# A change to a kernel

A Trainium2 kernel in raw Bass for eight cores. Each change is traced through the code before it is run; then its result is given, and at the end why.

## The inputs

From the reference program:

~~~python
kernel_name = 'mk_adaln_d1_jaxref_2048_7e5292'
~~~

The reference program's inputs, by name, type and shape, before any split over the cores:

~~~text
L0_attn_x: float32 [8, 2048, 2048]
L0_attn_Wq: float32 [2048, 2048]
L0_attn_Wk: float32 [2048, 512]
L0_attn_Wv: float32 [2048, 512]
L0_attn_Wo: float32 [2048, 2048]
L0_ffn_gate_w: float32 [2048, 6144]
L0_ffn_up_w: float32 [2048, 6144]
L0_ffn_down_w: float32 [6144, 2048]
L0_ffn_gate_scale: float32 [6144]
L0_ffn_up_scale: float32 [6144]
L0_ffn_down_scale: float32 [2048]
L0_c: float32 [8, 2048]
L0_wmod: float32 [2048, 12288]
~~~

## The kernel

This version passes the check below. Parts that the changes do not touch are left out, as marked.

~~~python
import math
from contextlib import ExitStack
import numpy as np
import concourse.bass as bass
import concourse.mybir as mybir
from concourse.bass_utils import run_bass_kernel_spmd
F32 = mybir.dt.float32
BF16 = mybir.dt.bfloat16
F8 = mybir.dt.float8e4
AF = mybir.ActivationFunctionType
ALU = mybir.AluOpType
AX = mybir.AxisListType
D = 2048
T = 2048
NK = 16
H, HK, HD = 16, 4, 128
I = 6144
NM = 48
EPS = 1e-5
QSCALE = 1.0 / math.sqrt(HD)
BIG = 1e30
SA, CA, GA_, SB, CB, GB_ = range(6)
_CACHE = {}
MODS = [(v, s) for s in range(4) for v in (SB, CB)]
MOD_STEP = [0, 1, 2, 3, 4, 5, 7, 8]
WB_SEQ = [["wv"] + [("m",) + MODS[i] for i in range(6)] + ["wq2"]
          + [("m", GA_, s) for s in range(4)],
          ["wk", "wq1"] + [("m",) + MODS[i] for i in (6, 7)] + ["wq3"]]
def attention_plan():
    plan = [[] for _ in range(262)]
    def put(tiles, first, slots):
        n = 16 * len(tiles)
        for i in range(n):
            sl = plan[first + i * slots // n]
            tile, kc = tiles[i // 16], i % 16
            if sl and sl[-1][0] == tile:
                sl[-1][2] = kc + 1
            else:
                sl.append([tile, kc, kc + 1])
    for j in range(15):
        tiles = [("q", j + 1, r) for r in range(4)]
        if j in MOD_STEP:
            tiles.append(("m",) + MODS[MOD_STEP.index(j)])
        if j == 12:
            tiles.insert(2, ("m", GA_, 0))
        if j == 13:
            tiles.insert(1, ("m", GA_, 1))
        if j == 14:
            tiles.insert(0, ("m", GA_, 2))
        put(tiles, 16 * j, 16)
    put([("m", GA_, 3)] + [("wo", t) for t in range(4)], 240, 20)
    return plan
PLAN = attention_plan()
def dense_order():
    order = [("m", CA, s) for s in range(4)]
    order += [("v", tc) for tc in range(8)]
    order += [("k", tt, kh) for tt in range(2) for kh in range(4)]
    order += [("v", tc) for tc in range(8, 16)]
    for i in range(8):
        order += [("k", 2 + i // 4, i % 4), ("sa", i)]
    order += [("b", 0), ("b", 1)]
    order += [("q", 0, r) for r in range(4)]
    for sl in PLAN:
        order += [tile for tile, lo, hi in sl if hi == 16]
    order += [("wo", t) for t in range(4, 64)]
    return order
ORDER = dense_order()
IDX = {key: i for i, key in enumerate(ORDER)}
LN1 = ([(b, dc) for s in range(4) for b in range(2) for dc in range(4 * s, 4 * s + 4)]
       + [(b, dc) for b in (2, 3) for dc in range(16)])
LN2_WO = {w0 + i: (16 * b + 2 * i, 16 * b + 2 * i + 2)
          for b, w0 in enumerate((19, 35, 51)) for i in range(8)}
LN2_FF = {2 + i: (48 + 2 * i, 50 + 2 * i) for i in range(8)}
FF_MOD = {52: 0, 62: 1, 72: 2, 82: 3}
DN_LAG = [6 * tc // 8 for tc in range(8)]
NSL = 262
def pos(b):
    return (b + 2) % 4
def key_blocks(qc):
    return min(qc + 1, 5)
def build():
    nc = bass.Bass("TRN2", target_bir_lowering=False)
    stack = ExitStack()
    def dram(name, shape, dtype, kind):
        return nc.dram_tensor(name, shape, dtype, kind=kind).ap()
# ... lines 86 to 90 left out
    wmod = dram("wmod", [D, 6 * D], F32, "ExternalInput")
# ... lines 92 to 98 left out
    mask = dram("mask", [128, 2, 128], F32, "ExternalInput")
# ... lines 100 to 102 left out
    BASE, LIMIT = 16640, 229344
    def sb(name, shape, dtype, off):
        size = int(np.prod(shape[1:])) * mybir.dt.size(dtype)
        assert off % 32 == 0 and off + size <= LIMIT, (name, off, size)
        return nc.alloc_sbuf_tensor_at(name, shape, dtype, offset=off)
    O_S = BASE
    id_bf = sb("id_bf", [128, 128], BF16, O_S)
    s_mask = sb("s_mask", [128, 2, 128], BF16, O_S + 256)
# ... lines 111 to 114 left out
    modc = sb("modc", [128, 4, 16], F32, O_S + 2048)
# ... lines 116 to 124 left out
    bias = sb("bias", [128, 2, 4], F32, O_S + 4256)
    O_C = O_S + 4608
    csib = sb("csib", [128, 16, 128], BF16, O_C)
    wot = sb("wot", [128, 2, 512], F32, O_C)
    O_H = O_C + 4096
    h = sb("h", [128, 4, 16, 512], BF16, O_H)
    wos = sb("wos", [128, 4, 16, 512], BF16, O_H)
    fuse = sb("fuse", [128, NM, 1024], BF16, O_H)
    O_A = O_H + 65536
    at = sb("at", [128, 4, 16, 512], BF16, O_A)
    O_K = O_A + 65536
    kv_at = [(O_A + 16384 * pos(0) + 12288, O_A + 16384 * pos(1) + 12288),
             (O_A + 16384 * pos(2) + 12288, O_A + 16384 * pos(3) + 12288),
             (O_K, O_K + 4096), (O_K + 8192, O_K + 12288)]
    k_fm = [sb("k_fm%d" % g, [128, T], BF16, kv_at[g][0]) for g in range(4)]
    v_tm = [sb("v_tm%d" % g, [128, 16, 128], BF16, kv_at[g][1]) for g in range(4)]
    gu8 = sb("gu8", [128, 2, 2, 16, 512], F8, O_A + 32768)
    ga_b = sb("ga_b", [128, D], F32, O_K)
    gb_b = sb("gb_b", [128, D], F32, O_K)
    ds_b = sb("ds_b", [128, 4, 512], F32, O_K + 8192)
    yx = sb("yx", [128, 2, 512], F32, O_K + 8192)
    yt = sb("yt", [128, 2, 512], F32, O_K + 12288)
    O_B = O_K + 16384
    wb = sb("wb", [128, 2, 16, 512], BF16, O_B)
    x1c = [sb("x1c%d" % i, [128, D], F32, off) for i, off in
           enumerate((O_B + 16384, O_B + 24576, O_K + 8192))]
    ws = sb("ws", [128, 16, 512], BF16, O_B + 16384)
    O_Q = O_B + 32768
    q_fm = sb("q_fm", [128, 2, 4, 512], BF16, O_Q)
    s_p = sb("s_p", [128, 3, 640], BF16, O_Q + 8192)
    s_pt = sb("s_pt", [128, 2, 5, 4, 128], BF16, O_Q + 12032)
    h2st = sb("h2st", [128, 3, 512], BF16, O_Q + 16384)
    sy = sb("sy", [128, 2, 512], BF16, O_Q + 19456)
    h2b = [sb("h2b0", [128, 16, 512], BF16, O_B),
           sb("h2b1", [128, 16, 512], BF16, O_Q)]
    wa = [sb("wa0", [128, 16, 512], BF16, O_Q),
          sb("wa1", [128, 16, 512], BF16, O_H + 49152)]
    sah = sb("sah", [128, 2, 16, 256], BF16, O_Q)
    xs = [sb("xs%d" % i, [128, D], F32, O_A + 16384 * i + 4096) for i in range(2)]
    wq0 = [sb("wq0%d" % i, [128, 8, 512], BF16, O_A + 16384 * i + 4096)
           for i in range(2)]
    xh_at = [O_A + 16384 * (2 + i // 3) + 4096 * (i % 3) for i in range(6)]
    xh_at += [O_A, O_A + 16384]
    xh1 = [sb("xh1%d" % i, [128, D], BF16, xh_at[i]) for i in range(8)]
    sarep = sb("sarep", [128, 16, 128], BF16, O_A + 32768 + 4096)
    xh2 = [sb("xh2%d" % b, [128, 4, D], BF16, off) for b, off in
           enumerate((O_Q, O_A + 32768, O_A + 49152, O_A))]
# ... lines 172 to 176 left out
    PSf = nc.alloc_psum_tensor("PSf", [128, 4096], F32)
    def bank(i, w=512):
        return PSf[:, 512 * i:512 * i + w]
    def sem(name):
        return stack.enter_context(nc.semaphore(name))
    d_c = sem("d_c")
    d_k = sem("d_k")
    d_x = [sem("d_x%d" % i) for i in range(2)]
    d_wa = [sem("d_wa%d" % i) for i in range(2)]
    d_sah = [sem("d_sah%d" % i) for i in range(2)]
    d_wq0 = sem("d_wq0")
    d_wb = [sem("d_wb%d" % i) for i in range(2)]
    d_wo = [sem("d_wo%d" % i) for i in range(4)]
    d_ws = sem("d_ws")
    d_xr = [sem("d_xr%d" % i) for i in range(3)]
# ... lines 192 to 206 left out
    ln_mm = sem("ln_mm")
    ln_ea = sem("ln_ea")
    ln_ed = sem("ln_ed")
    l2_mm = sem("l2_mm")
    l2_ev = sem("l2_ev")
    mod_c = sem("mod_c")
    sa_rep = sem("sa_rep")
    bias_c = sem("bias_c")
    hs_a = sem("hs_a")
    hs_d = sem("hs_d")
    hs_p = sem("hs_p")
    kb_d = sem("kb_d")
    kb_p = sem("kb_p")
    dt_mm = sem("dt_mm")
    dt_fr = [sem("dt_fr%d" % i) for i in range(2)]
    at_qk = sem("at_qk")
    at_mx = sem("at_mx")
# ... lines 224 to 241 left out
    dn_y = sem("dn_y")
    def slab(w, c0, n=512):
        return w[:, c0:c0 + n].rearrange("(c p) n -> p c n", p=128)
    def done(*tile):
        return IDX[tile] + 1
    def landed(*what):
        key = what[0] if len(what) == 1 else what
        for slot in range(2):
            if key in WB_SEQ[slot]:
                return slot, 16 * (WB_SEQ[slot].index(key) + 1)
    def x1_landed(e):
        e.wait_ge(d_x1[0], 96)
        e.wait_ge(d_x1[1], 80)
        e.wait_ge(d_x1[2], 80)
    def sync_program(e):
# ... lines 257 to 263 left out
        def load_x(tc):
            e.dma_start(x1c[tc % 3][:, :], xin[tc * 128:(tc + 1) * 128, :]
                        ).then_inc(d_xr[tc % 3], 16)
        def store_h2(i):
            e.wait_ge(l2_ev, i + 1)
            i -= 32
            e.dma_start(h2s[:, i // 16, i % 16, :],
                        h2st[:, i % 3, :]).then_inc(d_hs[i % 3], 16)
        e.wait_ge(dt_mm, done("q", 15, 3))
        load_x(0)
        load_x(1)
# ... lines 275 to 305 left out
            def load_yx(t):
                g = 32 * f + t
                s, tok = t // 8, f * 1024 + t % 8 * 128
                if g >= 2:
                    e.wait_ge(dn_y, g - 1)
                e.dma_start(yx[:, g % 2, :],
                            x1s[tok:tok + 128, s * 512:(s + 1) * 512]
                            ).then_inc(d_yx[g % 2], 16)
# ... lines 314 to 321 left out
                if t + 2 < 32:
                    load_yx(t + 2)
        e.wait_ge(d_y[0], 512)
        e.wait_ge(d_y[1], 512)
    def gpsimd_program(e):
        e.dma_start(id_bf[:, :], ident).then_inc(d_k, 16)
        e.dma_start(s_mask[:, :, :], mask).then_inc(d_k, 16)
        def load_ca(s):
            if s >= 2:
                e.wait_ge(dt_mm, done("m", CA, s - 2))
            e.dma_start(wa[s % 2][:, :, :], slab(wmod, CA * D + s * 512)
                        ).then_inc(d_wa[s % 2], 16)
        def load_sa(i):
            if i < 2:
                e.wait_ge(dt_mm, done("m", CA, 2))
            else:
                e.wait_ge(dt_mm, done("sa", i - 2))
            e.dma_start(sah[:, i % 2, :, :], slab(wmod, SA * D + i * 256, 256)
                        ).then_inc(d_sah[i % 2], 16)
        def load_wb(slot, w, c0):
            e.dma_start(wb[:, slot, :, :], slab(w, c0)).then_inc(d_wb[slot], 16)
        def load_mod(v, s):
            load_wb(landed("m", v, s)[0], wmod, v * D + s * 512)
        load_ca(0)
        load_ca(1)
        load_wb(0, wv, 0)
        load_ca(2)
        load_ca(3)
        load_wb(1, wk, 0)
        for i in range(6):
            load_sa(i)
        e.wait_ge(ln_xh, 16)
        for i in range(2):
            e.dma_start(wq0[i][:, :, :], wq[1024 * i:1024 * (i + 1), 0:512]
                        .rearrange("(c p) n -> p c n", p=128)).then_inc(d_wq0, 16)
        load_sa(6)
        load_sa(7)
        e.wait_ge(bias_c, 2)
        load_mod(*MODS[0])
        load_wb(1, wq, 512)
        for b in range(1, 4):
            for dc in range(16):
                e.tensor_scalar(h[:, b, dc, :], h[:, b, dc, :],
                                modc[:, 0, dc:dc + 1], None, ALU.add
                                ).then_inc(hs_p, 1)
            e.tensor_scalar(k_fm[b][:, :], k_fm[b][:, :], bias[:, 1, b:b + 1], None,
                            ALU.add).then_inc(kb_p, 1)
        for i in range(1, 3):
            e.wait_ge(dt_mm, done("m", *MODS[i - 1]))
            load_mod(*MODS[i])
        for i in range(3, 6):
            e.wait_ge(dt_mm, done("m", *MODS[i - 1]))
            load_mod(*MODS[i])
        e.wait_ge(dt_mm, done("m", *MODS[5]))
        load_wb(0, wq, 1024)
        e.wait_ge(dt_mm, done("q", 7, 3))
        load_mod(*MODS[6])
        e.wait_ge(dt_mm, done("m", *MODS[6]))
        load_mod(*MODS[7])
        e.wait_ge(dt_mm, done("m", *MODS[7]))
        load_wb(1, wq, 1536)
        for s in range(4):
            if s == 0:
                e.wait_ge(dt_mm, done("q", 11, 3))
            else:
                e.wait_ge(dt_mm, done("m", GA_, s - 1))
            load_mod(GA_, s)
            e.wait_ge(dt_mm, done("q", 12 + s, 3))
            e.dma_start(wos[:, s, :, :], slab(wo, s * 512)).then_inc(d_wo[s], 16)
        def load_gu(n):
            p = n % 12
            e.dma_start(gu8[:, n % 2, 0, :, :], slab(gw, p * 512)).then_inc(
                d_gu[n % 2], 16)
            e.dma_start(gu8[:, n % 2, 1, :, :], slab(uw, p * 512)).then_inc(
                d_gu[n % 2], 16)
        def load_d8(n):
            s, pc = n % 24 // 6, n % 6
            o = n - 8
            if o >= 0:
                if o % 6 == 5:
                    e.wait_ge(dn_mm, 8 * (o // 6 + 1))
                else:
                    e.wait_ge(dn_pc, 5 * (o // 6) + o % 6 + 1)
            e.dma_start(d8[n % 8][:, :, :],
                        dw[pc * 1024:(pc + 1) * 1024, s * 512:(s + 1) * 512]
                        .rearrange("(c p) n -> p c n", p=128)).then_inc(
                            d_d8[n % 8], 16)
        def load_gb(s):
            e.dma_start(ws[:, :, :], slab(wmod, GB_ * D + s * 512)).then_inc(d_ws, 16)
        e.wait_ge(l2_mm, 32)
        load_gu(0)
# ... lines 413 to 440 left out
    def tensor_program(e):
        def four(dst, chunks, dc):
            for c in range(4):
                mm = e.transpose(dst.bitcast(BF16)[:, c * 128:(c + 1) * 128],
                                 chunks[c][:, dc * 128:(dc + 1) * 128], id_bf[:, :])
            return mm
        def ln1_tile(L):
            b, dc = LN1[L]
            if dc == 0:
                e.wait_ge(ln_xh, 4 * (b + 1))
            if L >= 4:
                e.wait_ge(ln_ea if L % 2 == 0 else ln_ed, L // 2 - 1)
            k = b % 2 * 4
            four(bank(L % 4), xh1[k:k + 4], dc).then_inc(ln_mm, 1)
        def ln2_tile(i, base):
            b, dc = i // 16, i % 16
            if dc == 0:
                e.wait_ge(ln_xh, 20 + 4 * b)
            if i >= 4:
                e.wait_ge(l2_ev, i - 3)
            four(bank(base + i % 4), [xh2[b][:, c, :] for c in range(4)], dc
                 ).then_inc(l2_mm, 1)
        def dense(tile, lo=0, hi=16):
            t = IDX[tile]
            out = bank(6 + t % 2)
            if lo == 0 and t >= 2:
                e.wait_ge(dt_fr[t % 2], t // 2)
            if tile[0] == "m" and tile[1] == CA:
                s = tile[2]
                e.wait_ge(d_wa[s % 2], 16 * (s // 2 + 1))
                for kc in range(16):
                    mm = e.matmul(out, csib[:, kc, :], wa[s % 2][:, kc, :],
                                  start=(kc == 0), stop=(kc == 15))
            elif tile[0] == "m":
                slot, count = landed(*tile)
                if lo == 0:
                    e.wait_ge(d_wb[slot], count)
                for kc in range(lo, hi):
                    mm = e.matmul(out, csib[:, kc, :], wb[:, slot, kc, :],
                                  start=(kc == 0), stop=(kc == 15))
            elif tile[0] == "sa":
# ... lines 482 to 487 left out
            elif tile[0] == "b":
                for kc in range(16):
                    mm = e.matmul(out, sarep[:, kc, :], wb[:, tile[1], kc, :],
                                  start=(kc == 0), stop=(kc == 15))
            elif tile[0] == "v":
                tc = tile[1]
                if tc == 0:
                    e.wait_ge(d_wb[0], 16)
                if tc % 4 == 0:
                    e.wait_ge(ln_ea, 8 * max(tc // 4 + 1, 2))
                    e.wait_ge(ln_ed, 8 * max(tc // 4 + 1, 2))
                for kc in range(16):
                    mm = e.matmul(out, h[:, tc // 4, kc,
                                         tc % 4 * 128:(tc % 4 + 1) * 128],
                                  wb[:, 0, kc, :],
                                  start=(kc == 0), stop=(kc == 15))
            elif tile[0] == "k":
                tt, kh = tile[1:]
                if tile == ("k", 0, 0):
                    e.wait_ge(d_wb[1], 16)
# ... lines 508 to 511 left out
            elif tile[0] == "q":
                j, r = tile[1:]
                g, tt = j // 4, j % 4
                if lo == 0 and r == 0:
                    if j == 0:
                        e.wait_ge(d_wq0, 32)
                        e.wait_ge(hs_a, 8)
                        e.wait_ge(hs_d, 8)
                    elif g == 0:
                        e.wait_ge(hs_p, 16 * tt)
                    elif tt == 0:
                        slot, count = landed("wq%d" % g)
                        e.wait_ge(d_wb[slot], count)
                for kc in range(lo, hi):
                    w = wq0[kc // 8][:, kc % 8, :] if g == 0 else wb[:, g % 2, kc, :]
                    mm = e.matmul(out, w[:, r * 128:(r + 1) * 128], h[:, tt, kc, :],
                                  start=(kc == 0), stop=(kc == 15))
            else:
# ... lines 530 to 534 left out
                for kc in range(lo, hi):
                    mm = e.matmul(out, at[:, pos(tc // 4), kc,
                                          tc % 4 * 128:(tc % 4 + 1) * 128],
                                  wos[:, s, kc, :],
                                  start=(kc == 0), stop=(kc == 15))
            if hi == 16:
                mm.then_inc(dt_mm, 1)
        e.wait_ge(d_k, 32)
        e.wait_ge(c_rep, 1)
        for s in range(4):
            dense(("m", CA, s))
            for L in range(8 * s, 8 * s + 8):
                ln1_tile(L)
        for tc in range(8):
            dense(("v", tc))
        for i in range(8):
            dense(("k", i // 4, i % 4))
            ln1_tile(32 + 2 * i)
            ln1_tile(33 + 2 * i)
        for tc in range(8, 12):
            dense(("v", tc))
            for L in range(16 + 4 * tc, 20 + 4 * tc):
                ln1_tile(L)
        for tc in range(12, 16):
            dense(("v", tc))
        for i in range(8):
            dense(("k", 2 + i // 4, i % 4))
            dense(("sa", i))
        e.wait_ge(sa_rep, 1)
        for i in range(2):
            dense(("b", i))
        for r in range(4):
            dense(("q", 0, r))
        for m in range(NSL):
            todo = PLAN[m]
            if m < 256:
                j, r = m // 16, m % 4
                g, qc = j // 4, m // 4 % 16
                if m % 16 < 4:
                    q = IDX["q", j, r]
                    e.wait_ge(dt_fr[q % 2], q // 2 + 1)
                if m == 0:
                    e.wait_ge(kb_d, 1)
                    e.wait_ge(ln_ea, 32)
                    e.wait_ge(ln_ed, 32)
                elif m % 64 == 0:
                    e.wait_ge(kb_p, g)
                if m >= 2:
                    e.wait_ge(at_ex, m - 1)
                nb = key_blocks(qc)
                c0 = qc - nb + 1
                o = m % 2 * 1024
                ql = q_fm[:, j % 2, r, qc % 4 * 128:(qc % 4 + 1) * 128]
# ... lines 588 to 603 left out
            if 2 <= m < 258:
# ... lines 605 to 609 left out
                for b in range(nb):
                    mm = e.transpose(
                        bank(4).bitcast(BF16)[:, b * 128:(b + 1) * 128],
                        s_p[:, it % 3, b * 128:(b + 1) * 128], id_bf[:, :])
                mm.then_inc(at_tr, 1)
            for part in todo[1:]:
                dense(*part)
            if m >= 6 and (m - 6) % 4 == 0 and m - 6 < 256:
                k = (m - 6) // 4
                g, qc = k // 16, k % 16
                nb = key_blocks(qc)
                e.wait_ge(at_te, 4 * (k + 1))
                if k >= 1:
                    e.wait_ge(at_ae, k)
                for b in range(nb):
                    mm = e.matmul(
                        bank(5), v_tm[g][:, qc - nb + 1 + b, :],
                        s_pt[:, k % 2, b, :, :].rearrange("p a b -> p (a b)"),
                        start=(b == 0), stop=(b == nb - 1))
                mm.then_inc(at_av, 1)
        for w in range(4, 64):
            dense(("wo", w))
            if w in LN2_WO:
                for i in range(*LN2_WO[w]):
                    ln2_tile(i, 0)
        for f in range(2):
            for u in range(96):
# ... lines 637 to 648 left out
                for kc in range(16):
                    mm = e.matmul(bank(g % 2 * 2),
                                  gu8[:, p % 2, 0, kc, mi * 128:(mi + 1) * 128],
                                  h2b[tt][:, kc, :],
                                  start=(kc == 0), stop=(kc == 15))
                mm.then_inc(gg_mm, 1)
                if g >= 2:
                    e.wait_ge(gu_fu, g - 1)
                for kc in range(16):
                    mm = e.matmul(bank(g % 2 * 2 + 1),
                                  gu8[:, p % 2, 1, kc, mi * 128:(mi + 1) * 128],
                                  h2b[tt][:, kc, :],
                                  start=(kc == 0), stop=(kc == 15))
                mm.then_inc(gu_mm, 1)
                if f == 0 and u in LN2_FF:
                    for i in range(*LN2_FF[u]):
# ... lines 665 to 668 left out
                if f == 0 and u in FF_MOD:
# ... lines 670 to 673 left out
                    for kc in range(16):
                        mm = e.matmul(bank(4 + s), csib[:, kc, :], ws[:, kc, :],
                                      start=(kc == 0), stop=(kc == 15))
                    mm.then_inc(gb_mm, 1)
            for rnd in range(24 + DN_LAG[7]):
                for tc in range(8):
# ... lines 680 to 698 left out
                    if pc == 5:
                        mm.then_inc(dn_mm, 1)
                    elif tc == 7:
                        mm.then_inc(dn_pc, 1)
    def vector_program(e):
        own = [0]
        def mark(ins):
            own[0] += 1
            ins.then_inc(dv, 1)
        def settle():
            e.wait_ge(dv, own[0])
        def spread(n):
            settle()
            mark(e.bn_aggr(mv[:, n, :], bn[:, n % 2, :]))
            settle()
            e.tensor_scalar(vare[:, n:n + 1], mv[:, n, 1:2], EPS, None,
                            ALU.add).then_inc(ln_var, 1)
        def stats(n, tile):
            for i in range(4):
                mark(e.bn_stats(bn[:, n % 2, 6 * i:6 * i + 6],
                                tile[:, 512 * i:512 * (i + 1)]))
            spread(n)
        def inverse(n):
            e.wait_ge(ln_sd, n + 1)
            mark(e.reciprocal(rstd[:, n:n + 1], sd[:, n:n + 1]))
            settle()
        def ln1_chunk(n):
            if n < 16:
                e.wait_ge(d_x[n % 2], 16 * (n // 2 + 1))
                stats(n, xs[n % 2])
        def ln1_normal(n):
            inverse(n)
            if n in (8, 12):
                e.wait_ge(ln_mm, 28 + (n - 8))
            e.tensor_scalar(xh1[n % 8][:, :], xs[n % 2][:, :], mv[:, n, 0:1],
                            rstd[:, n:n + 1], ALU.subtract,
                            ALU.mult).then_inc(ln_xh, 1)
        def ln1_evict(L):
            b, dc = LN1[L]
            e.wait_ge(ln_mm, L + 1)
            e.tensor_scalar(h[:, b, dc, :], bank(L % 4).bitcast(BF16)[:, 0:512],
                            modc[:, 1, dc:dc + 1], None, ALU.mult
                            ).then_inc(ln_ed, 1)
        def diagonals(t, dst, n):
            e.wait_ge(dt_mm, t + 1)
            eye = id_bf[:, :].unsqueeze(1).broadcast_to([128, 2, 128])
            for i in range(n // 2):
                settle()
                mark(e.tensor_tensor(
                    junk[:, :, :], bank(6 + t % 2)[:, i * 256:(i + 1) * 256]
                    .rearrange("p (a b) -> p a b", a=2), eye, ALU.mult))
                settle()
                ins = e.tensor_reduce(dst[:, 2 * i:2 * i + 2], junk[:, :, :], AX.X,
                                      ALU.add)
                if i < n // 2 - 1:
                    mark(ins)
            ins.then_inc(dt_fr[t % 2], 1)
            e.wait_ge(dt_fr[t % 2], t // 2 + 1)
        def mod_columns(t, v, s):
            row = {SA: 0, CA: 1, SB: 2, CB: 3}[v]
            dst = modc[:, row, 4 * s:4 * s + 4]
            diagonals(t, dst, 4)
            if v in (CA, CB):
                e.tensor_scalar(dst, dst, 1.0, None, ALU.add).then_inc(mod_c, 1)
        def replicate(dst, src, sig):
            for kc in range(16):
                ins = e.tensor_scalar(dst[:, kc, :], id_bf[:, :], 0.0,
                                      src[:, kc:kc + 1], ALU.mult, ALU.add)
            ins.then_inc(sig, 1)
        e.wait_ge(c_sil, 1)
        e.wait_ge(d_c, 32)
        e.wait_ge(d_k, 32)
        replicate(csib, csil, c_rep)
        ln1_chunk(0)
        for n in range(8):
            if n < 7:
                ln1_chunk(n + 1)
            ln1_normal(n)
        for s in range(4):
            mod_columns(IDX["m", CA, s], CA, s)
            e.wait_ge(mod_c, 1 + s)
            for L in range(8 * s + 1, 8 * s + 8, 2):
                ln1_evict(L)
        ln1_chunk(8)
        for n in range(8, 16):
            ln1_chunk(n + 1)
            ln1_normal(n)
        for L in range(33, 64, 2):
            ln1_evict(L)
        for i in range(8):
            diagonals(IDX["sa", i], modc[:, 0, 2 * i:2 * i + 2], 2)
        replicate(sarep, modc[:, 0, :], sa_rep)
        for dc in range(1, 16, 2):
            e.tensor_scalar(h[:, 0, dc, :], h[:, 0, dc, :], modc[:, 0, dc:dc + 1],
                            None, ALU.add).then_inc(hs_d, 1)
        for i in range(2):
            diagonals(IDX["b", i], bias[:, i, :], 4)
            e.sem_inc(bias_c, 1)
        e.tensor_scalar(k_fm[0][:, :], k_fm[0][:, :], bias[:, 1, 0:1], None,
                        ALU.add).then_inc(kb_d, 1)
        def q_evict(j, r):
            t = IDX["q", j, r]
            e.wait_ge(dt_mm, t + 1)
            e.tensor_scalar(q_fm[:, j % 2, r, :], bank(6 + t % 2), -QSCALE, None,
                            ALU.mult).then_inc(dt_fr[t % 2], 1)
        def gate_row(dst, src, sg):
            settle()
            mark(e.tensor_scalar(sg, src, 0.0, 2.0, ALU.is_ge, ALU.mult))
            settle()
            return e.scalar_tensor_tensor(dst, sg, 1.0, src, ALU.subtract, ALU.mult)
        def ga_evict(t, s):
            e.wait_ge(dt_mm, t + 1)
            dst = ga_b[:, s * 512:(s + 1) * 512]
            for half in range(2):
# ... lines 813 to 819 left out
                else:
                    ins.then_inc(dt_fr[t % 2], 1)
                    e.wait_ge(dt_fr[t % 2], t // 2 + 1)
                mark(e.tensor_scalar(part, part, 0.25, None, ALU.max))
# ... lines 824 to 828 left out
                else:
                    ins.then_inc(ga_ok, 1)
        def wo_evict(w):
            tc, s = w // 4, w % 4
            t = IDX["wo", w]
            x1 = x1c[tc % 3][:, s * 512:(s + 1) * 512]
            if w < 4:
                e.wait_ge(ga_ok, s + 1)
            e.wait_ge(dt_mm, t + 1)
            e.tensor_tensor(wot[:, w % 2, :], bank(6 + t % 2),
                            ga_b[:, s * 512:(s + 1) * 512],
                            ALU.mult).then_inc(dt_fr[t % 2], 1)
            e.wait_ge(dt_fr[t % 2], t // 2 + 1)
            if s == 0:
                e.wait_ge(d_xr[tc % 3], 16 * (tc // 3 + 1))
            e.tensor_tensor(x1, wot[:, w % 2, :], x1, ALU.add).then_inc(wo_x1, 1)
            e.wait_ge(wo_x1, w + 1)
            mark(e.bn_stats(bn[:, tc % 2, 6 * s:6 * s + 6], x1))
            if s == 3:
                spread(16 + tc)
        def ln2_scale(n):
            inverse(n)
            e.tensor_scalar(nmr[:, n:n + 1], mv[:, n, 0:1], rstd[:, n:n + 1], -1.0,
                            ALU.mult, ALU.mult).then_inc(ln_rs, 1)
        for r in range(4):
            q_evict(0, r)
        for m in range(NSL):
            if m < 256:
                w = 128 * key_blocks(m // 4 % 16)
                e.wait_ge(at_qk, m + 1)
                e.tensor_reduce(negmax[:, m % 2:m % 2 + 1],
                                PSf[:, m % 2 * 1024:m % 2 * 1024 + w], AX.X,
                                ALU.min).then_inc(at_mx, 1)
            if 1 <= m < 257:
# ... lines 863 to 871 left out
            if m >= 7 and (m - 7) % 4 == 0 and m - 7 < 256:
# ... lines 873 to 875 left out
                e.tensor_scalar(
                    at[:, pos(qc // 4), 4 * g:4 * g + 4,
                       qc % 4 * 128:(qc % 4 + 1) * 128],
                    bank(5).rearrange("p (a b) -> p a b", a=4),
                    bias[:, 0, g:g + 1], None, ALU.add).then_inc(at_ae, 1)
            for tile, lo, hi in PLAN[m]:
                if hi < 16:
# ... lines 883 to 897 left out
        for f in range(2):
# ... lines 899 to 920 left out
            for t in range(32):
# ... lines 922 to 931 left out
                e.tensor_tensor(yt[:, g % 2, :], yt[:, g % 2, :], yx[:, g % 2, :],
                                ALU.add).then_inc(dn_y, 1)
    def scalar_program(e):
        def root(n):
            e.wait_ge(ln_var, n + 1)
            e.sqrt(sd[:, n:n + 1], vare[:, n:n + 1]).then_inc(ln_sd, 1)
        def ln1_evict(L):
            b, dc = LN1[L]
            e.wait_ge(ln_mm, L + 1)
            e.activation(h[:, b, dc, :], bank(L % 4).bitcast(BF16)[:, 0:512],
                         AF.Identity, bias=0.0,
                         scale=modc[:, 1, dc:dc + 1]).then_inc(ln_ea, 1)
        def ln2_normal(n):
            e.wait_ge(ln_rs, n - 15)
            e.activation(xh2[n // 4 - 4][:, n % 4, :], x1c[(n - 16) % 3][:, :],
                         AF.Identity, bias=nmr[:, n:n + 1],
                         scale=rstd[:, n:n + 1]).then_inc(ln_xh, 1)
        def ln2_evict(i, base):
            b, dc = i // 16, i % 16
# ... lines 951 to 953 left out
            else:
                k = i - 32
                dst = h2st[:, k % 3, :]
                if k >= 3:
                    e.wait_ge(d_hs[k % 3], 16 * (k // 3))
            e.activation(dst, bank(base + i % 4).bitcast(BF16)[:, 0:512],
                         AF.Identity, bias=modc[:, 2, dc:dc + 1],
                         scale=modc[:, 3, dc:dc + 1]).then_inc(l2_ev, 1)
        def v_evict(tc):
            t = IDX["v", tc]
            e.wait_ge(dt_mm, t + 1)
            for g in range(4):
                ins = e.copy(v_tm[g][:, tc, :],
                             bank(6 + t % 2)[:, g * 128:(g + 1) * 128])
            ins.then_inc(dt_fr[t % 2], 1)
        def k_evict(tt, kh):
            t = IDX["k", tt, kh]
            e.wait_ge(dt_mm, t + 1)
            e.copy(k_fm[kh][:, tt * 512:(tt + 1) * 512],
                   bank(6 + t % 2)).then_inc(dt_fr[t % 2], 1)
        e.wait_ge(d_c, 32)
        e.activation(csil[:, :], cvec[:, :], AF.Silu, bias=0.0,
                     scale=1.0).then_inc(c_sil, 1)
        for n in range(8):
            root(n)
        for s in range(4):
            e.wait_ge(mod_c, 1 + s)
            for L in range(8 * s, 8 * s + 8, 2):
                ln1_evict(L)
        for tc in range(8):
            v_evict(tc)
            root(8 + tc)
        for i in range(8):
            k_evict(i // 4, i % 4)
            ln1_evict(32 + 2 * i)
        for tc in range(8, 12):
            v_evict(tc)
            ln1_evict(16 + 4 * tc)
            ln1_evict(18 + 4 * tc)
        for tc in range(12, 16):
            v_evict(tc)
        for i in range(8):
            k_evict(2 + i // 4, i % 4)
        e.wait_ge(sa_rep, 1)
        for dc in range(0, 16, 2):
            e.activation(h[:, 0, dc, :], h[:, 0, dc, :], AF.Identity,
                         bias=modc[:, 0, dc:dc + 1], scale=1.0).then_inc(hs_a, 1)
        for m in range(258):
            if m >= 2:
                it = m - 2
                quad = it // 4
                nb = key_blocks(quad % 16)
                e.wait_ge(at_tr, it + 1)
                if it % 4 == 0 and quad >= 2:
                    e.wait_ge(at_av, quad - 1)
                e.copy(s_pt[:, quad % 2, 0:nb, it % 4, :],
                       bank(4).bitcast(BF16)[:, 0:128 * nb].rearrange(
                           "p (a b) -> p a b", a=nb)).then_inc(at_te, 1)
            if m < 256:
                w = 128 * key_blocks(m // 4 % 16)
# ... lines 1014 to 1031 left out
        for f in range(2):
            for u in range(96):
# ... lines 1034 to 1038 left out
                e.activation(sy[:, g % 2, :], bank(g % 2 * 2), AF.Silu, bias=0.0,
                             scale=gsus[:, m:m + 1]).then_inc(gu_si, 1)
                if f == 0 and u in LN2_FF:
                    for i in range(*LN2_FF[u]):
# ... lines 1043 to 1051 left out
def _host_consts():
    i = np.arange(128)[:, None]
    j = np.arange(128)[None, :]
    mask = np.zeros((128, 2, 128), np.float32)
    mask[:, 0, :] = np.where(j > i, 0.0, BIG)
    mask[:, 1, :] = np.where(j <= i, 0.0, BIG)
    return mask, np.eye(128, dtype=np.float32)
# ... lines 1059 to 1061 left out
    mask, ident = _host_consts()
# ... lines 1063 to 1091 left out
~~~

## The check

Each version is built for the chip and then run in the instruction-level simulator with its race detector on. The run must end, and the outputs must be finite and agree with the reference within bounds. A version can fail by a data race, a semaphore race, a deadlock, NaN or inf, wrong values, a read of memory that it has not written, or a refusal by the build. The simulator fills memory that was never written with NaN and refuses most reads of bytes that still belong to an earlier tile.

## Change 1, to the kernel above

~~~diff
--- before.py
+++ after.py
@@ -51,13 +51,18 @@
     put([("m", GA_, 3)] + [("wo", t) for t in range(4)], 240, 20)
     return plan
 PLAN = attention_plan()
+HEAD = ([("k", tt, kh) for tt in range(2) for kh in range(4)]
+        + [("v", tc) for tc in range(8, 16)]
+        + [("k", tt, kh) for tt in range(2, 4) for kh in range(4)])
+SA_BEHIND = {("k", 0, 3): 0, ("k", 1, 1): 1, ("k", 1, 3): 2, ("v", 9): 3,
+             ("v", 11): 4, ("v", 14): 5, ("k", 2, 1): 6, ("k", 3, 1): 7}
 def dense_order():
     order = [("m", CA, s) for s in range(4)]
     order += [("v", tc) for tc in range(8)]
-    order += [("k", tt, kh) for tt in range(2) for kh in range(4)]
-    order += [("v", tc) for tc in range(8, 16)]
-    for i in range(8):
-        order += [("k", 2 + i // 4, i % 4), ("sa", i)]
+    for tile in HEAD:
+        order.append(tile)
+        if tile in SA_BEHIND:
+            order.append(("sa", SA_BEHIND[tile]))
     order += [("b", 0), ("b", 1)]
     order += [("q", 0, r) for r in range(4)]
     for sl in PLAN:
@@ -66,8 +71,7 @@
     return order
 ORDER = dense_order()
 IDX = {key: i for i, key in enumerate(ORDER)}
-LN1 = ([(b, dc) for s in range(4) for b in range(2) for dc in range(4 * s, 4 * s + 4)]
-       + [(b, dc) for b in (2, 3) for dc in range(16)])
+LN1 = [(b, dc) for b in range(4) for dc in range(16)]
 LN2_WO = {w0 + i: (16 * b + 2 * i, 16 * b + 2 * i + 2)
           for b, w0 in enumerate((19, 35, 51)) for i in range(8)}
 LN2_FF = {2 + i: (48 + 2 * i, 50 + 2 * i) for i in range(8)}
@@ -133,11 +137,12 @@
     O_A = O_H + 65536
     at = sb("at", [128, 4, 16, 512], BF16, O_A)
     O_K = O_A + 65536
-    kv_at = [(O_A + 16384 * pos(0) + 12288, O_A + 16384 * pos(1) + 12288),
-             (O_A + 16384 * pos(2) + 12288, O_A + 16384 * pos(3) + 12288),
-             (O_K, O_K + 4096), (O_K + 8192, O_K + 12288)]
+    kv_at = [(O_A + 45056, O_A + 12288), (O_A + 61440, O_A + 28672),
+             (O_K + 4096, O_K), (O_K + 12288, O_K + 8192)]
     k_fm = [sb("k_fm%d" % g, [128, T], BF16, kv_at[g][0]) for g in range(4)]
     v_tm = [sb("v_tm%d" % g, [128, 16, 128], BF16, kv_at[g][1]) for g in range(4)]
+    v_two = [sb("v_two0", [128, 2, 8192], BF16, O_A + 12288),
+             sb("v_two1", [128, 2, 4096], BF16, O_K)]
     gu8 = sb("gu8", [128, 2, 2, 16, 512], F8, O_A + 32768)
     ga_b = sb("ga_b", [128, D], F32, O_K)
     gb_b = sb("gb_b", [128, D], F32, O_K)
@@ -157,8 +162,8 @@
     sy = sb("sy", [128, 2, 512], BF16, O_Q + 19456)
     h2b = [sb("h2b0", [128, 16, 512], BF16, O_B),
            sb("h2b1", [128, 16, 512], BF16, O_Q)]
-    wa = [sb("wa0", [128, 16, 512], BF16, O_Q),
-          sb("wa1", [128, 16, 512], BF16, O_H + 49152)]
+    wa = [sb("wa%d" % i, [128, 16, 512], BF16, off) for i, off in
+          enumerate((O_Q, O_H + 49152, O_H + 32768, O_K))]
     sah = sb("sah", [128, 2, 16, 256], BF16, O_Q)
     xs = [sb("xs%d" % i, [128, D], F32, O_A + 16384 * i + 4096) for i in range(2)]
     wq0 = [sb("wq0%d" % i, [128, 8, 512], BF16, O_A + 16384 * i + 4096)
@@ -181,8 +186,9 @@
         return stack.enter_context(nc.semaphore(name))
     d_c = sem("d_c")
     d_k = sem("d_k")
+    d_m = sem("d_m")
     d_x = [sem("d_x%d" % i) for i in range(2)]
-    d_wa = [sem("d_wa%d" % i) for i in range(2)]
+    d_wa = [sem("d_wa%d" % i) for i in range(4)]
     d_sah = [sem("d_sah%d" % i) for i in range(2)]
     d_wq0 = sem("d_wq0")
     d_wb = [sem("d_wb%d" % i) for i in range(2)]
@@ -212,9 +218,7 @@
     mod_c = sem("mod_c")
     sa_rep = sem("sa_rep")
     bias_c = sem("bias_c")
-    hs_a = sem("hs_a")
     hs_d = sem("hs_d")
-    hs_p = sem("hs_p")
     kb_d = sem("kb_d")
     kb_p = sem("kb_p")
     dt_mm = sem("dt_mm")
@@ -325,15 +329,13 @@
         e.wait_ge(d_y[1], 512)
     def gpsimd_program(e):
         e.dma_start(id_bf[:, :], ident).then_inc(d_k, 16)
-        e.dma_start(s_mask[:, :, :], mask).then_inc(d_k, 16)
+        e.dma_start(s_mask[:, :, :], mask).then_inc(d_m, 16)
         def load_ca(s):
-            if s >= 2:
-                e.wait_ge(dt_mm, done("m", CA, s - 2))
-            e.dma_start(wa[s % 2][:, :, :], slab(wmod, CA * D + s * 512)
-                        ).then_inc(d_wa[s % 2], 16)
+            e.dma_start(wa[s][:, :, :], slab(wmod, CA * D + s * 512)
+                        ).then_inc(d_wa[s], 16)
         def load_sa(i):
             if i < 2:
-                e.wait_ge(dt_mm, done("m", CA, 2))
+                e.wait_ge(dt_mm, done("m", CA, 0))
             else:
                 e.wait_ge(dt_mm, done("sa", i - 2))
             e.dma_start(sah[:, i % 2, :, :], slab(wmod, SA * D + i * 256, 256)
@@ -342,29 +344,23 @@
             e.dma_start(wb[:, slot, :, :], slab(w, c0)).then_inc(d_wb[slot], 16)
         def load_mod(v, s):
             load_wb(landed("m", v, s)[0], wmod, v * D + s * 512)
-        load_ca(0)
-        load_ca(1)
+        for s in range(4):
+            load_ca(s)
         load_wb(0, wv, 0)
-        load_ca(2)
-        load_ca(3)
         load_wb(1, wk, 0)
-        for i in range(6):
+        for i in range(5):
             load_sa(i)
         e.wait_ge(ln_xh, 16)
         for i in range(2):
             e.dma_start(wq0[i][:, :, :], wq[1024 * i:1024 * (i + 1), 0:512]
                         .rearrange("(c p) n -> p c n", p=128)).then_inc(d_wq0, 16)
-        load_sa(6)
-        load_sa(7)
+        for i in range(5, 8):
+            load_sa(i)
         e.wait_ge(bias_c, 2)
         load_mod(*MODS[0])
         load_wb(1, wq, 512)
-        for b in range(1, 4):
-            for dc in range(16):
-                e.tensor_scalar(h[:, b, dc, :], h[:, b, dc, :],
-                                modc[:, 0, dc:dc + 1], None, ALU.add
-                                ).then_inc(hs_p, 1)
-            e.tensor_scalar(k_fm[b][:, :], k_fm[b][:, :], bias[:, 1, b:b + 1], None,
+        for g in range(1, 4):
+            e.tensor_scalar(k_fm[g][:, :], k_fm[g][:, :], bias[:, 1, g:g + 1], None,
                             ALU.add).then_inc(kb_p, 1)
         for i in range(1, 3):
             e.wait_ge(dt_mm, done("m", *MODS[i - 1]))
@@ -467,9 +463,9 @@
                 e.wait_ge(dt_fr[t % 2], t // 2)
             if tile[0] == "m" and tile[1] == CA:
                 s = tile[2]
-                e.wait_ge(d_wa[s % 2], 16 * (s // 2 + 1))
+                e.wait_ge(d_wa[s], 16)
                 for kc in range(16):
-                    mm = e.matmul(out, csib[:, kc, :], wa[s % 2][:, kc, :],
+                    mm = e.matmul(out, csib[:, kc, :], wa[s][:, kc, :],
                                   start=(kc == 0), stop=(kc == 15))
             elif tile[0] == "m":
                 slot, count = landed(*tile)
@@ -494,8 +490,8 @@
                 if tc == 0:
                     e.wait_ge(d_wb[0], 16)
                 if tc % 4 == 0:
-                    e.wait_ge(ln_ea, 8 * max(tc // 4 + 1, 2))
-                    e.wait_ge(ln_ed, 8 * max(tc // 4 + 1, 2))
+                    e.wait_ge(ln_ea, 8 * (tc // 4 + 1))
+                    e.wait_ge(ln_ed, 8 * (tc // 4 + 1))
                 for kc in range(16):
                     mm = e.matmul(out, h[:, tc // 4, kc,
                                          tc % 4 * 128:(tc % 4 + 1) * 128],
@@ -515,10 +511,8 @@
                 if lo == 0 and r == 0:
                     if j == 0:
                         e.wait_ge(d_wq0, 32)
-                        e.wait_ge(hs_a, 8)
-                        e.wait_ge(hs_d, 8)
-                    elif g == 0:
-                        e.wait_ge(hs_p, 16 * tt)
+                    if g == 0:
+                        e.wait_ge(hs_d, 16 * (tt + 1))
                     elif tt == 0:
                         slot, count = landed("wq%d" % g)
                         e.wait_ge(d_wb[slot], count)
@@ -539,27 +533,28 @@
                                   start=(kc == 0), stop=(kc == 15))
             if hi == 16:
                 mm.then_inc(dt_mm, 1)
-        e.wait_ge(d_k, 32)
+        e.wait_ge(d_k, 16)
         e.wait_ge(c_rep, 1)
-        for s in range(4):
+        dense(("m", CA, 0))
+        for s in range(1, 4):
             dense(("m", CA, s))
-            for L in range(8 * s, 8 * s + 8):
-                ln1_tile(L)
+            for L in range(8 if s == 1 else 4):
+                ln1_tile(L if s == 1 else 4 * s + L)
         for tc in range(8):
             dense(("v", tc))
-        for i in range(8):
-            dense(("k", i // 4, i % 4))
-            ln1_tile(32 + 2 * i)
-            ln1_tile(33 + 2 * i)
-        for tc in range(8, 12):
-            dense(("v", tc))
-            for L in range(16 + 4 * tc, 20 + 4 * tc):
-                ln1_tile(L)
-        for tc in range(12, 16):
-            dense(("v", tc))
-        for i in range(8):
-            dense(("k", 2 + i // 4, i % 4))
-            dense(("sa", i))
+            if tc < 4:
+                for L in range(16 + 4 * tc, 20 + 4 * tc):
+                    ln1_tile(L)
+        for tile in HEAD:
+            dense(tile)
+            if tile in SA_BEHIND:
+                dense(("sa", SA_BEHIND[tile]))
+            if tile[:2] == ("k", 1):
+                for L in range(32 + 4 * tile[2], 36 + 4 * tile[2]):
+                    ln1_tile(L)
+            if tile[0] == "v" and tile[1] < 12:
+                for L in range(16 + 4 * tile[1], 20 + 4 * tile[1]):
+                    ln1_tile(L)
         e.wait_ge(sa_rep, 1)
         for i in range(2):
             dense(("b", i))
@@ -575,6 +570,7 @@
                     e.wait_ge(dt_fr[q % 2], q // 2 + 1)
                 if m == 0:
                     e.wait_ge(kb_d, 1)
+                    e.wait_ge(d_m, 16)
                     e.wait_ge(ln_ea, 32)
                     e.wait_ge(ln_ed, 32)
                 elif m % 64 == 0:
@@ -729,7 +725,7 @@
         def ln1_normal(n):
             inverse(n)
             if n in (8, 12):
-                e.wait_ge(ln_mm, 28 + (n - 8))
+                e.wait_ge(ln_mm, 16 if n == 8 else 32)
             e.tensor_scalar(xh1[n % 8][:, :], xs[n % 2][:, :], mv[:, n, 0:1],
                             rstd[:, n:n + 1], ALU.subtract,
                             ALU.mult).then_inc(ln_xh, 1)
@@ -767,30 +763,47 @@
             ins.then_inc(sig, 1)
         e.wait_ge(c_sil, 1)
         e.wait_ge(d_c, 32)
-        e.wait_ge(d_k, 32)
+        e.wait_ge(d_k, 16)
         replicate(csib, csil, c_rep)
         ln1_chunk(0)
-        for n in range(8):
-            if n < 7:
-                ln1_chunk(n + 1)
+        for n in range(4):
+            ln1_chunk(n + 1)
             ln1_normal(n)
-        for s in range(4):
+        for s in range(2):
+            mod_columns(IDX["m", CA, s], CA, s)
+        e.wait_ge(mod_c, 2)
+        for L in range(1, 8, 2):
+            ln1_evict(L)
+        for n in range(4, 8):
+            ln1_chunk(n + 1)
+            ln1_normal(n)
+        for s in range(2, 4):
             mod_columns(IDX["m", CA, s], CA, s)
             e.wait_ge(mod_c, 1 + s)
-            for L in range(8 * s + 1, 8 * s + 8, 2):
+            for L in range(4 * s + 1, 4 * s + 4, 2):
                 ln1_evict(L)
-        ln1_chunk(8)
+        for L in range(17, 32, 2):
+            ln1_evict(L)
         for n in range(8, 16):
             ln1_chunk(n + 1)
             ln1_normal(n)
-        for L in range(33, 64, 2):
-            ln1_evict(L)
-        for i in range(8):
+        def sa_columns(i):
             diagonals(IDX["sa", i], modc[:, 0, 2 * i:2 * i + 2], 2)
+        for tile in HEAD:
+            if tile in SA_BEHIND:
+                sa_columns(SA_BEHIND[tile])
+            if tile[:2] == ("k", 1):
+                for L in range(33 + 4 * tile[2], 36 + 4 * tile[2], 2):
+                    ln1_evict(L)
+            if tile[0] == "v" and tile[1] < 12:
+                for L in range(17 + 4 * tile[1], 20 + 4 * tile[1], 2):
+                    ln1_evict(L)
         replicate(sarep, modc[:, 0, :], sa_rep)
-        for dc in range(1, 16, 2):
-            e.tensor_scalar(h[:, 0, dc, :], h[:, 0, dc, :], modc[:, 0, dc:dc + 1],
+        def shift(b, dc):
+            e.tensor_scalar(h[:, b, dc, :], h[:, b, dc, :], modc[:, 0, dc:dc + 1],
                             None, ALU.add).then_inc(hs_d, 1)
+        for dc in range(16):
+            shift(0, dc)
         for i in range(2):
             diagonals(IDX["b", i], bias[:, i, :], 4)
             e.sem_inc(bias_c, 1)
@@ -851,8 +864,12 @@
             e.tensor_scalar(nmr[:, n:n + 1], mv[:, n, 0:1], rstd[:, n:n + 1], -1.0,
                             ALU.mult, ALU.mult).then_inc(ln_rs, 1)
         for r in range(4):
+            for dc in range(4 * r, 4 * r + 4):
+                shift(1, dc)
             q_evict(0, r)
         for m in range(NSL):
+            if m < 32:
+                shift(2 + m // 16, m % 16)
             if m < 256:
                 w = 128 * key_blocks(m // 4 % 16)
                 e.wait_ge(at_qk, m + 1)
@@ -962,9 +979,10 @@
         def v_evict(tc):
             t = IDX["v", tc]
             e.wait_ge(dt_mm, t + 1)
-            for g in range(4):
-                ins = e.copy(v_tm[g][:, tc, :],
-                             bank(6 + t % 2)[:, g * 128:(g + 1) * 128])
+            for i in range(2):
+                ins = e.copy(v_two[i][:, :, tc * 128:(tc + 1) * 128],
+                             bank(6 + t % 2)[:, i * 256:(i + 1) * 256]
+                             .rearrange("p (a b) -> p a b", a=2))
             ins.then_inc(dt_fr[t % 2], 1)
         def k_evict(tt, kh):
             t = IDX["k", tt, kh]
@@ -974,30 +992,37 @@
         e.wait_ge(d_c, 32)
         e.activation(csil[:, :], cvec[:, :], AF.Silu, bias=0.0,
                      scale=1.0).then_inc(c_sil, 1)
-        for n in range(8):
+        for n in range(4):
             root(n)
-        for s in range(4):
+        e.wait_ge(mod_c, 2)
+        for L in range(0, 8, 2):
+            ln1_evict(L)
+        for n in range(4, 8):
+            root(n)
+        for s in range(2, 4):
             e.wait_ge(mod_c, 1 + s)
-            for L in range(8 * s, 8 * s + 8, 2):
+            for L in range(4 * s, 4 * s + 4, 2):
                 ln1_evict(L)
         for tc in range(8):
             v_evict(tc)
-            root(8 + tc)
-        for i in range(8):
-            k_evict(i // 4, i % 4)
-            ln1_evict(32 + 2 * i)
-        for tc in range(8, 12):
-            v_evict(tc)
-            ln1_evict(16 + 4 * tc)
-            ln1_evict(18 + 4 * tc)
-        for tc in range(12, 16):
-            v_evict(tc)
-        for i in range(8):
-            k_evict(2 + i // 4, i % 4)
-        e.wait_ge(sa_rep, 1)
-        for dc in range(0, 16, 2):
-            e.activation(h[:, 0, dc, :], h[:, 0, dc, :], AF.Identity,
-                         bias=modc[:, 0, dc:dc + 1], scale=1.0).then_inc(hs_a, 1)
+            if tc < 4:
+                ln1_evict(16 + 4 * tc)
+                ln1_evict(18 + 4 * tc)
+            if tc % 2 == 0:
+                root(8 + tc // 2)
+        for tile in HEAD:
+            if tile[0] == "v":
+                v_evict(tile[1])
+                if tile[1] < 12:
+                    ln1_evict(16 + 4 * tile[1])
+                    ln1_evict(18 + 4 * tile[1])
+                continue
+            k_evict(*tile[1:])
+            if tile[1] == 0:
+                root(12 + tile[2])
+            if tile[1] == 1:
+                ln1_evict(32 + 4 * tile[2])
+                ln1_evict(34 + 4 * tile[2])
         for m in range(258):
             if m >= 2:
                 it = m - 2
~~~

### Trace

1. Hunks in order.
 - HEAD/SA_BEHIND reorder tiles k, v8-15 and sa, which alters IDX, dt_mm counts and banks 6/7. LN1 becomes plain (b, dc).
 - kv_at moves k_fm/v_tm. New aliases are v_two0 and v_two1. wa grows to four buffers (O_Q, h block 3, h block 2, O_K) with four d_wa.
 - d_m is split from d_k; hs_a and hs_p go.
 - GpSimd loads all four CA slabs unwaited, load_sa moves, and the h adds are removed.
 - PE: CA waits, v waits 8*(tc//4+1), hs_d waits for q, new interleave, d_m wait at m == 0.
 - DVE: ln_mm thresholds 16/32, chunk order, sa_columns inside HEAD, shift() for all four blocks.
 - ACT: paired v copies, new root and evict order.

2. Addresses. h block b is O_H+16384b. wa[1] and wa[2] are blocks 3 and 2, and wa[3] covers all of O_K. Are these bytes overwritten too early? Block 2 is first written by evict L=32 and block 3 by L=48, after `e.wait_ge(ln_mm, L + 1)`. Those transposes follow the CA matmuls on PE, and the Trainium skill's TensorE page says matmuls complete in program order. O_K is first written by v_evict(0) after dt_mm 5, past CA 3. sah overlays only wa[0], and `done("m", CA, 0)` covers its one reader.

3. kv layout. v_two0 starts at O_A+12288, 16384 bytes per row: rows at O_A+12288 and O_A+28672, which are v_tm0 and v_tm1. v_two1 rows are O_K and O_K+8192, v_tm2 and v_tm3. Bank columns 0:256 hold g=0,1 and 256:512 hold g=2,3, so names and bytes agree. Both patterns keep partitions in dim 0, legal for ACT from PSUM to SBUF. k_fm0 is at O_A+45056 and k_fm1 at O_A+61440. xs ends at O_A+12288 and O_A+28672; xh1 slots end at 45056 and 61440 at most. No live bytes overlap. at for g=3 takes offset 12288 of each block, when kv of g=0 and 1 is finished.

4. New indices: CA 0-3, v0-7 4-11, k00-k03 12-15, sa0 16, k10 17, k11 18, sa1 19, k12 20, k13 21, sa2 22, v8 23, v9 24, sa3 25, v10 26, v11 27, sa4 28, v12-14 29-31, sa5 32, v15 33, k20 34, k21 35, sa6 36, k22-k31 37-40, sa7 41, k32 42, k33 43, b 44-45, q0 46-49. The total before b is 44 as before, so later indices stand. Each tile waits for its same-parity predecessor, so dt_fr counts remain exact with DVE and ACT both incrementing.

5. Opening. DVE makes normals 0-3 from ACT roots 0-3; chunk(4) needs only the slot released by normal(2), though the xs loads on sync are left out. PE does CA0, CA1, then L0-7; L0 waits ln_xh 4, L4 waits ln_ea 1. ACT waits mod_c 2 and evicts dc 0-6 even, reading four of the eight columns ready by then. DVE evicts 1,3,5,7 after mod_c 2. ACT then does roots 4-7, which normals 4-7 use. CA2 is followed by L8-11, CA3 by L12-15; evicts on both sides name exactly those, behind mod_c 3 and 4.

6. Could ACT's root(9), after v_evict(2), L24 and L26, deadlock? It waits ln_var 10, so chunk(9), which DVE issues after evicting L17-31. PE's v3 needs v1 evicted. L28 needs ln_ea 13 (L24 done), L30 needs 14 (L26 done), L29 and L31 need ln_ed 13 and 14 (L25, L27). PE therefore produces L31 without ACT passing root(9); DVE reaches chunk(9) and the knot opens.

7. Reuse of xh1: L0-15 are b=0 and L16-31 b=1, so ln_mm 16 before n=8 and 32 before n=12 are exact. Roots 8-11 come with v0,2,4,6, roots 12-15 with k00-k03. chunk(15) follows normal(13), whose root 13 is behind k01, so root 15 after k03 is fed.

8. HEAD trips. PE: k11 (18) waits dt_fr[0] 9, sa0 evicted by DVE once normal 15 is finished. k13 (21) waits for sa1. v8 waits 24 on both evict counters, and L0-47 give 24 each. v11 (27) waits for sa3, and DVE only needs L49 and L51 first. DVE's per-tile order is sa then odd L; PE issues tile, sa, then L. ACT handles tile then even L. v12's wait of 32 matches L63. k blocks 2 and 3 come after the v8 and v12 waits.

9. sah loads. GpSimd issues sa0-4, the last waiting on sa2, then waits ln_xh 16, already needed before DVE serves sa0. sa3 and sa4 are loaded before PE wants them; load_sa(5) waits sa3. No cycle appears. The sa matmul lines are left out.

10. shift in place. Are unshifted h reads finished? Before shift(0) DVE has waited dt_mm 42 (sa7); block 0 and 1 readers are far earlier. Blocks 2 and 3 are shifted after dt_mm 46, past k33 (43). Are ACT's even-dc writes ordered before DVE reads them? PE waited ln_ea 32 and ln_ed 32 at v12, and dt_mm for sa7 carries that to DVE, its own odd writes included. modc row 0 is complete through the dt_fr wait in diagonals.

11. hs_d has one incrementer. q(0,0) waits 16; q(1,0) waits 32, with block 1 shifted between q_evict(0,r). q(2,0) stands in PE slot 16 and waits 48; `shift(2 + m // 16, m % 16)` reaches 48 at DVE m=15, before that iteration's waits. DVE iteration 14 depends on slots up to 14 as printed (its softmax lines are left out). q(3,0) at slot 32 waits 64, reached at m=31. No circular wait is shown.

12. GpSimd now adds bias to k_fm[1..3] sooner. Is ACT's last k_evict ordered before it? bias_c 2 follows b0 and b1; b0 (44) waits dt_fr[0] 22 (k32) and b1 (45) waits dt_fr[1] 22 (k33). Earlier k tiles precede these. PE reads behind kb_p g. Removing hs_p takes its printed q wait along with it.

13. d_m and sarep. id_bf alone raises d_k, so 16 is exact and unmixed. s_mask enters with attention, behind `e.wait_ge(d_m, 16)` at m == 0; the mask lines are left out. sarep overlays xh1[1], last read by L47, before sa7's dt_mm.

14. Weighing: no fault was met. The riskiest accesses are the in-place shifts of blocks 2 and 3 inside attention, closed by `e.wait_ge(hs_d, 16 * (tt + 1))` on the reading side and dt_mm 46 on the writing side. The root(9) wait closes through the two-deep bank reuse. The forecast is a pass, with residual doubt over lines left out.

Verdict before the run: it passes the check (chance of passing: 87 in 100).

### Result

The version read memory that it had not written, or went out of bounds.

~~~text
RuntimeError: Attempt to read data for sbuf tensor v_tm0_70 (id: 33) accessed memory that's potentially conflicting with
  - v_two0_74 (line 111, 
~~~

## Trying a fix

The message, cut after "(line 111,", says that a read through `v_tm0_70` met bytes that the simulator holds as belonging to `v_two0_74`. The new `v_evict` copies V only through `v_two[i]`, while PE still reads `v_tm[g]` in the matmul into bank 5. Step 3's arithmetic holds: `v_two0` rows start at O_A+12288 and O_A+28672, where `v_tm0` and `v_tm1` lie. Equal addresses do not suffice, because most reads are refused where the bytes belong to another allocation, this matmul's among them. The `e.copy(v_two[i]...)` line set this off. Writer and reader need one handle. Reading through `v_two[g // 2]`, row `g % 2`, keeps the paired copies and mends all four groups, since `v_tm2` and `v_tm3` have the same mismatch with `v_two1`. No other printed line reads `v_tm`.

~~~diff
--- before.py
+++ after.py
@@ -620,5 +620,6 @@
                 for b in range(nb):
                     mm = e.matmul(
-                        bank(5), v_tm[g][:, qc - nb + 1 + b, :],
+                        bank(5), v_two[g // 2][:, g % 2, (qc - nb + 1 + b) * 128:
+                                               (qc - nb + 2 + b) * 128],
                         s_pt[:, k % 2, b, :, :].rearrange("p a b -> p (a b)"),
                         start=(b == 0), stop=(b == nb - 1))
~~~

The stationary operand keeps its bytes and its 128 by 128 shape: token block c of group g is columns 128c to 128c+128 of row g % 2, exactly what `v_evict` wrote. No count, wait or address changes. The gaps of `v_two0` hold other tensors, but the slice reads none of them. The remaining risk is a left-out reader of `v_tm`, or an ordering fault later in attention that this refusal hid. Chance of passing: 86 in 100.

The patched version passed the check.

The pass confirms that reading V through `v_two`, the handle that wrote it, removes the refusal; it was not run on a chip. The patch only quiets the check: PE reads the same bytes under the same waits as before. It gives up no part of the change, and the paired copies stay. The `v_tm` allocation has no printed user left and could be deleted.

## Why change 1 failed

The deciding rule is the check's: most reads of bytes that still belong to another tile are refused, and the run shows that a second allocation at the same address counts as another tile. In the passing kernel, `e.copy(v_tm[g][:, tc, :], ...)` wrote under the name that was read. By this code a chip would read the right values, so only the checker objects; not run on a chip.

The trace in hindsight. Step 3 went wrong where it closed with "so names and bytes agree". The bytes agree; the names do not. The step took equal addresses as enough, without asking which handle PE reads through. Setting the matmul operand beside the new copy, with the check's rule, would have shown the refusal.

Step 14 repeats the error in "no fault was met" and ranks the in-place shifts as the riskiest accesses; the alias read was riskier. The row addresses in step 3 hold, and the patched version relies on them.

To carry over. When a change writes a buffer through a new overlapping allocation, find every read of the old one: this checker ties bytes to the allocation that wrote them, so identical addresses and sound ordering do not by themselves make the read acceptable.
